# A change to a kernel

A Trainium2 kernel in raw Bass. Each change is traced through the code before it is run; then its result is given, and at the end why.

## The inputs

From the reference program:

~~~python
kernel_name = 'mk_conv_attn_hybrid_d4_conv_nchw128_r4_25f6aa'
~~~

The reference program's inputs, by name, type and shape:

~~~text
x: float32 [16, 32, 16, 16]
L0_conv_w_theta: float32 [4, 32]
L0_conv_w_phi: float32 [4, 32]
L0_conv_w_g: float32 [16, 32]
L0_conv_w_o: float32 [32, 16]
L0_conv_gamma: float32 [1]
L1_conv_gamma: float32 [32]
L1_conv_beta: float32 [32]
L1_conv_W_in: float32 [128, 32]
L1_conv_conv_w: float32 [64, 1, 4]
L1_conv_conv_b: float32 [64]
L1_conv_W_x: float32 [34, 64]
L1_conv_W_dt: float32 [64, 2]
L1_conv_b_dt: float32 [64]
L1_conv_A_log: float32 [64, 16]
L1_conv_D_skip: float32 [64]
L1_conv_W_out: float32 [32, 64]
L1_conv_W_p: float32 [32, 32]
L1_conv_b_p: float32 [32]
L1_conv_s1: float32 [1]
L1_conv_s2: float32 [1]
L2_attn_Wq: float32 [256, 32]
L2_attn_Wk: float32 [256, 32]
L2_attn_Wv: float32 [256, 32]
L2_attn_Wu: float32 [32, 256]
L2_attn_bu: float32 [32]
L2_ffn_router_w: float32 [32, 8]
L2_ffn_router_b: float32 [8]
L2_ffn_expert_w: float32 [8, 32, 32]
L2_ffn_expert_b: float32 [8, 32]
L3_attn_edge_index: int32 [2, 1048576]
L3_attn_edge_values: float32 [1048576]
L3_attn_positions: float32 [65536, 3]
L3_attn_qkv_w: float32 [32, 96]
L3_attn_qkv_b: float32 [96]
L3_attn_proj_w: float32 [32, 32]
L3_attn_proj_b: float32 [32]
L3_attn_gate_w: float32 [4, 1]
L3_attn_gate_b: float32 [4]
L3_ffn_ffn_w1: float32 [33, 19, 32, 128]
L3_ffn_ffn_b1: float32 [33, 19, 128]
L3_ffn_ffn_w2: float32 [33, 19, 128, 32]
L3_ffn_ffn_b2: float32 [33, 19, 32]
L3_ffn_wq: float32 [33, 19, 32, 32]
L3_ffn_wk: float32 [33, 19, 32, 32]
L3_ffn_wv: float32 [33, 19, 32, 32]
L3_ffn_wo: float32 [33, 19, 32, 32]
L3_ffn_attn_mask: bool [33, 19]
L3_ffn_ffn_mask: bool [33, 19]
~~~

## The kernel

This version passes the check below. Parts that the changes do not touch are left out, as marked.

~~~python
from contextlib import ExitStack
from itertools import islice
import concourse.bass as bass
from concourse import mybir
ALU = mybir.AluOpType
ACT = mybir.ActivationFunctionType
F32 = mybir.dt.float32
BF16 = mybir.dt.bfloat16
I32 = mybir.dt.int32
U32 = mybir.dt.uint32
U8 = mybir.dt.uint8
AX_X = mybir.AxisListType.X
AX_XY = mybir.AxisListType.XY
P = 128
C = 32
G = P // C
J = 4
N = 256
NT = J * N
HALF = 512
B = G * J
def broadcast_rows(ap, rows):
    return bass.AP(ap.tensor, ap.offset, [[0, rows]] + [list(x) for x in ap.ap])
def hybrid_kernel(nc, a, out):
    with ExitStack() as ctx:
        def sb(name, shape, dt=F32):
            return ctx.enter_context(nc.sbuf_tensor(name, shape, dt))
        def sem(name):
            return ctx.enter_context(nc.semaphore(name))
        ps = ctx.enter_context(nc.psum_tensor("ps", [P, 8, HALF], F32))
        def bank(k, n=1):
            return ps[:, k:k + n, :].rearrange("p a b -> p (a b)")
# ... lines 33 to 41 left out
        X = sb("X", [P, NT])
        xn = sb("xn", [P, NT])
        sq = sb("sq", [P, NT])
        rstd = sb("rstd", [P, NT])
# ... lines 46 to 66 left out
        S = 16
        PARTS = 3
        BC = PARTS * 2 * S
        w_rows = sb("w_rows", [P, 2, 2, S])
        pick_state = sb("pick_state", [BC, S, 2, 64], BF16)
        skip_diag = sb("skip_diag", [P, P])
        late = sb("late", [P, 32 * P])
        parts = late[0:BC, 0:J * HALF].bitcast(BF16)
        wout_nat = sb("wout_nat", [P, C])
        wout_t = sb("wout_t", [P, C])
        wout_m = sb("wout_m", [P, 1])
        work = sb("work", [P, 23 * NT])
        def area(at, n):
            return work[:, at * NT:(at + n) * NT]
        theta = area(0, 1)
        pool_w = area(1, 1)
        phi_bd = area(2, 1).rearrange("p (j g m) -> p j g m", j=J, g=G)
        gp_bd = area(3, 1).rearrange("p (j g m) -> p j g m", j=J, g=G)
        small = pool_w[:, 0:2 * N].rearrange("p (k j m) -> p k j m", k=2, j=J)
        pixels = lambda t, h: t[:, h * NT:(h + 1) * NT]
        att = area(4, 2)
        att_t = area(6, 2)
        vb = area(8, 1)
        mx0 = sb("mx0", [P, 32])
        sm0 = sb("sm0", [P, 32])
        rs0 = sb("rs0", [P, 32])
        TAPS = 4
        taps_in = area(21, 1)[:, 0:64 * TAPS].rearrange("p (d k) -> p d k", k=TAPS)
        w_taps = area(21, 1)[:, 256:256 + 2 * TAPS * 64].rearrange("p (v k d) -> p v k d", v=2, k=TAPS)
        skip_1 = area(21, 1)[:, 768:768 + P]
        skip_2 = area(21, 1)[:, 896:896 + P]
        u_act = area(5, 4)
        z_act = area(9, 4)
        dt_act = area(13, 4)
        dtu = area(17, 4)
        c_part = [area(1 + k, 1).bitcast(BF16)[:, 0:NT] for k in range(PARTS)]
        minus = sb("minus", [P, P], BF16)
        x1 = sb("x1", [P, J, N + TAPS - 1])
        x2 = sb("x2", [P, J, N + TAPS - 1])
        dA = sb("dA", [P, 2, NT])
        dBu = sb("dBu", [P, 2, NT])
        hst = sb("hst", [P, 2, NT])
# ... lines 109 to 117 stand in the diff
        bn6 = sb("bn6", [P, J, 6])
        bn2 = sb("bn2", [P, J, 2])
        rs4 = sb("rs4", [P, J])
        H2 = 8
        WT = N // C
        wq2 = sb("wq2", [C, H2, C])
        wk2 = sb("wk2", [C, H2, C])
        wv2 = sb("wv2", [C, H2, C])
        wu_nat = sb("wu_nat", [C, H2 * C])
        wu_t = sb("wu_t", [C, H2 * C])
        w_km = sb("w_km", [P, H2, P])
        w_vu = sb("w_vu", [P, H2 * C])
        b_u = sb("b_u", [P, 1])
        band = sb("band", [P, 3, C])
        older, upto, after = band[:, 0, :], band[:, 1, :], band[:, 2, :]
        idle_bf = sb("idle_bf", [P, HALF], BF16)
        zero_bf = sb("zero_bf", [P, P], BF16)
        qm = area(0, 8).rearrange("p (t h q) -> p t h q", h=H2, q=C)
        s2_buf = [area(8 + k, 1) for k in range(3)]
        pt_buf = [area(11 + k, 1) for k in range(2)]
        lu_buf = [area(13 + 2 * k, 2).rearrange("p (g m w q) -> p g m w q", g=G, m=WT, w=2) for k in range(2)]
        vm_buf = [area(19 + k, 1) for k in range(4)]
        PAD = C + N
        xpad = work[:, 17 * NT:17 * NT + J * PAD].rearrange("p (j t) -> p j t", t=PAD)
        UNITS = 2 * J
        SEGS = G * WT
        mx2 = sb("mx2", [P, 2, SEGS])
        sm2 = sb("sm2", [P, 2, SEGS])
        E2 = 8
        r_bd = sb("r_bd", [P, G, E2])
        e_bd = x1[:, :, :].rearrange("p j t -> p (j t)")[:, 0:NT].rearrange("p (e g c) -> p e g c", g=G, c=C)
        rb_all = sb("rb_all", [P, G, E2])
        THIRD = 3 * G * E2
        eb_bd = x2[THIRD:P, 0, 0:P]
        gate_t = area(13, 1)[THIRD:P, :]
        gate_parts = area(13, 1)[0:THIRD, 0:HALF].bitcast(BF16)
        pick_expert = area(18, 1)[0:THIRD, N:N + HALF].bitcast(BF16).rearrange("p (e g c) -> p e g c", e=E2, c=C)
        split = area(17, 1)[:, 0:3 * N // 2].bitcast(BF16).rearrange("p (t k e) -> p t k e", k=3, e=G * E2)
        rank = sb("rank", [P, E2])
        TT = 2 * J
# ... lines 158 to 180 left out
        cand_i = hC[:, 0, 0:SEG].bitcast(U32)
        cand = hC[:, 1, 0:SEG]
        k_a = hC[:, 1, SEG:2 * SEG].bitcast(I32)
        k_b = hC[:, 1, 2 * SEG:3 * SEG].bitcast(I32)
        k_key = hC[:, 1, 3 * SEG:4 * SEG].bitcast(I32)
# ... lines 186 to 202 left out
        col_hot = hC[:, 0, 0:SLOTS * C // 2].bitcast(BF16).rearrange("p (s c) -> p s c", c=C)
# ... lines 204 to 210 left out
        g_x = hC[:, 0, SLOTS * C // 2:SLOTS * C // 2 + GW].bitcast(I32)
        g_u = hC[:, 0, SLOTS * C // 2 + GW:SLOTS * C // 2 + 2 * GW]
# ... lines 213 to 244 left out
        vm3 = [flat2(hst), flat2(hC)]
        SC = G * BL * KN
        k3 = work[:, 6 * NT:6 * NT + J * BL * KN].rearrange("p (s k) -> p s k", k=KN)
        s3 = [work[:, 6 * NT + (j + 1) * SC:6 * NT + (j + 2) * SC] for j in range(J)]
# ... lines 249 to 320 left out
        gathered = sem("gathered")
# ... lines 322 to 388 left out
        act_chain = sem("act_chain")
        bd0_ready = sem("bd0_ready")
        first_ps = sem("first_ps")
        FIRST_PS = dict(theta=1, phi=2, g=3, logits=4, values=6, turned=7, out=9)
        first_sb = sem("first_sb")
        FIRST_SB = dict(theta=1, phi=2, g=3, values=4, exp=5, turned=7)
        pooled = sem("pooled")
        POOLED = dict(phi=1, phi_half=2, g=3)
        shifted0 = sem("shifted0")
        prob0 = sem("prob0")
        norm_in = sem("norm_in")
        centred = sem("centred")
        squared = sem("squared")
        variance = sem("variance")
        rstd_sb = sem("rstd_sb")
        bn_sb = sem("bn_sb")
        rs4_sb = sem("rs4_sb")
        normed = sem("normed")
        w1_dve = sem("w1_dve")
        win_sb = sem("win_sb")
        wdt_ps = sem("wdt_ps")
        x1_sb = sem("x1_sb")
        x12 = sem("x12")
        x2_sb = sem("x2_sb")
        taps_sb = sem("taps_sb")
        xz_ps = sem("xz_ps")
        uz_sb = sem("uz_sb")
        UZ = dict(u=1, z=3)
        dt_ps = sem("dt_ps")
        dt_parts = sem("dt_parts")
        dt_log = sem("dt_log")
        dt_sb = sem("dt_sb")
        dt_later = sem("dt_later")
        dtu_sb = sem("dtu_sb")
        w_rows_sb = sem("w_rows_sb")
        b_rows_ps = sem("b_rows_ps")
        b_rows_sb = sem("b_rows_sb")
        b_out = sem("b_out")
        b_in = [sem(f"b_in{k}") for k in range(4)]
        part_ps = sem("part_ps")
# ... lines 429 to 434 stand in the diff
        dbu_done = sem("dbu_done")
        scan_done = sem("scan_done")
        hc_done = sem("hc_done")
        gated = sem("gated")
        wp_ps = sem("wp_ps")
        x_new = sem("x_new")
        stored = sem("stored")
        block = ctx.enter_context(nc.Block())
        def load_w0(names):
            for g in range(G):
                r = slice(C * g, C * g + C)
                for k, name, rows in names:
                    yield nat0[C * g:C * g + rows, k, r], a["L0_conv_w_" + name]
        QUERY_KEY, VALUE = ((0, "theta", 4), (1, "phi", 4)), ((2, "g", 16),)
        def load_wo():
            for g in range(G):
                r = slice(C * g, C * g + C)
                yield nat0[r, 3, r], a["L1_conv_W_p"]
                yield wo_nat[r, C * g:C * g + 16], a["L0_conv_w_o"]
            yield gamma0[:, :], broadcast_rows(a["L0_conv_gamma"], P)
        def load_w1():
            over = lambda n, v: bass.AP(v.tensor, v.offset, [[0, n]] + [list(x) for x in v.ap])
            split = lambda n, t: t
            col = lambda v: v.rearrange("(c o) -> c o", o=1)
            for dst, name in ((ln_g, "gamma"), (ln_b, "beta"), (b_p[:, :], "b_p")):
                yield split(G, dst), over(G, col(a["L1_conv_" + name]))
            for g in range(G):
                r = slice(C * g, C * g + C)
                yield win_nat[r, :, :], a["L1_conv_W_in"].rearrange("(r e) c -> e r c", e=C)
                k = g % 2
                yield wout_nat[r, :], a["L1_conv_W_out"][:, C * k:C * k + C]
            yield taps_in.rearrange("p d k -> p (d k)"), \
                broadcast_rows(a["L1_conv_conv_w"].rearrange("d o k -> (d o k)"), P)
            yield s1[:, :], broadcast_rows(a["L1_conv_s1"], P)
            yield s2[:, :], broadcast_rows(a["L1_conv_s2"], P)
            for dst, name in ((conv_b, "conv_b"), (b_dt, "b_dt"), (d_skip, "D_skip")):
                yield split(2, dst[:, :]), over(2, col(a["L1_conv_" + name]))
            yield split(2, a_log[:, :]), over(2, a["L1_conv_A_log"])
            for v in range(2):
                r = slice(64 * v, 64 * v + 64)
# ... lines 475 to 491 left out
        n_ex = 16 * len(list(load_experts()))
# ... lines 493 to 511 left out
        n_w3 = 16 * len(list(load_w3()))
        n_w2 = 16 * len(list(load_w2()))
        n_w0 = 16 * len(list(load_w0(QUERY_KEY + VALUE)))
        n_wo = 16 * len(list(load_wo()))
        n_w1 = 16 * len(list(load_w1()))
# ... lines 517 to 569 left out
        def _(sp):
# ... lines 571 to 595 left out
            for r in range(PARTS):
                sp.wait_ge(part_round, r + 1)
                for j in range(J):
                    sp.dma_start(parts[2 * S * r:2 * S * (r + 1), j * NT:(j + 1) * NT],
                                 c_part[r][2 * S * j:2 * S * (j + 1), :]).then_inc(c_in, 16)
            sp.wait_ge(b_out, 16)
            late_weights = load_w3()
            for i in range(J * S):
                j, n = i // S, i % S
# ... lines 605 to 608 left out
                for v in range(2):
                    sp.dma_start(b_buf[i % 4][64 * v:64 * v + 64, :],
                                 broadcast_rows(b_dram[j, S * v + n, :], 64)).then_inc(b_in[i % 4], 16)
# ... lines 612 to 655 left out
        def _(pool):
# ... lines 657 to 718 left out
            for k in range(2):
                for v in range(2):
                    nc.gpsimd.tensor_scalar(w_rows[:, k, v, :], wx_t[:, 2 + k * S:2 + (k + 1) * S],
# ... lines 722 to 726 left out
            nc.gpsimd.tensor_copy(pick_state[:, :, :, :],
                                  diag[0:BC, :].rearrange("p (v n) -> p n v", v=2).unsqueeze(3)
                                  .to_broadcast([BC, S, 2, 64])).then_inc(w_rows_sb, 1)
# ... lines 730 to 744 left out
                link(nc.gpsimd.affine_select(out=upto[r, :], in_=upto[r, :], compare_op=ALU.is_ge,
                                             fill=0.0, base=0, pattern=[[1, C]], channel_multiplier=-1))
                link(nc.gpsimd.affine_select(out=after[r, :], in_=after[r, :], compare_op=ALU.is_gt,
                                             fill=0.0, base=0, pattern=[[-1, C]], channel_multiplier=1))
            pool.wait_ge(bd0_ready, 2)
            for t in (w_q3, w_k3, w_p3):
                link(nc.gpsimd.memset(t[:, :], 0.0))
            link(nc.gpsimd.memset(w_v3, 0.0))
            link(nc.gpsimd.memset(head_scale[:, :], float(C // H3) ** -0.5))
            for g in range(G):
                r = slice(C * g, C * g + C)
                link(nc.gpsimd.affine_select(out=head_scale[r, :], in_=head_scale[r, :],
                                             compare_op=ALU.is_ge, fill=0.0, base=0,
                                             pattern=[[-8, H3]], channel_multiplier=1))
                link(nc.gpsimd.affine_select(out=head_scale[r, :], in_=head_scale[r, :],
                                             compare_op=ALU.is_ge, fill=0.0, base=7,
                                             pattern=[[8, H3]], channel_multiplier=-1))
            nc.gpsimd.memset(b_v3[:, :], 0.0).then_inc(filled, 1)
            pool.wait_ge(filled, FILLED["w3"])
            nc.gpsimd.iota(rank[:, :], pattern=[[-1, E2]], base=E2, channel_multiplier=0,
                           allow_small_or_imprecise_dtypes=True).then_inc(filled, 1)
            def gather(i, done=gathered):
                nc.gpsimd.indirect_dma_start(
                    out=hit[:, i // C, 0, i % C:i % C + 1], out_offset=None,
                    in_=a["L3_attn_edge_values"].rearrange("(e o) -> e o", o=1),
                    in_offset=bass.IndirectOffsetOnAxis(ap=tab_i[:, i:i + 1], axis=0)).then_inc(done, 16)
            def state_input(i):
                j, n = i // S, i % S
                if i == 0:
                    pool.wait_ge(dtu_sb, 1)
                    pool.wait_ge(hot_used, 2)
                    pool.wait_ge(rows_sb, SLOTS // CHUNK)
                pool.wait_ge(b_in[i % 4], 32 * (i // 4 + 1))
                if i >= 2:
                    pool.wait_ge(scan_done, i - 1)
                nc.gpsimd.tensor_tensor(dBu[:, i % 2, :], dtu[:, j * NT:(j + 1) * NT], b_buf[i % 4],
                                        ALU.mult).then_inc(dbu_done, 1)
            def later_delta(j, quarter):
                r = slice(j * NT + quarter * N, j * NT + (quarter + 1) * N)
                pool.wait_ge(dt_log, j + 1)
# ... lines 785 to 790 stand in the diff
                if i + 2 < J * S:
                    state_input(i + 2)
                j, n = i // S, i % S
                if i == GATHER_STEPS[0]:
# ... lines 795 to 800 stand in the diff
            nc.gpsimd.memset(xpad[:, :, 0:C], 0.0).then_inc(filled, 1)
            def spaced_gather(i):
                pool.wait_ge(gathered, 16 * i)
                gather(i)
            for i in range(len(GATHER_STEPS), EARLY - 5):
                spaced_gather(i)
            pool.wait_ge(x_new, 2 * 2)
            pool.wait_ge(w_rows_sb, 1)
            pool.wait_ge(filled, FILLED["alone"])
            for v in range(2):
                nc.gpsimd.tensor_copy(pick_expert[:, :, 2 * v:2 * v + 2, :],
                                      pick_state[:, :, v, 0:C].rearrange("p (q e) c -> p e q c", e=E2))
            link(nc.gpsimd.memset(eb_bd, 0.0))
            nc.gpsimd.memset(e_bd, 0.0).then_inc(filled, 1)
            for i in range(EARLY - 5, EARLY):
                spaced_gather(i)
            pool.wait_ge(over_sb, 1)
            more = pool.value_load(over_i[0:1, 0:1], min_val=0, max_val=P)
            with pool.If(more > 0):
                pool.wait_ge(gathered, 16 * EARLY)
                with pool.Fori(0, EDGES // (P * GW)) as t:
                    for k, dst in ((0, g_row), (1, g_col)):
                        src = a["L3_attn_edge_index"][k, :].rearrange("(t p f) -> t p f", p=P, f=GW)
                        nc.gpsimd.dma_start(dst, src[bass.ds(t, 1), :, :].rearrange(
                            "o p f -> (o p) f")).then_inc(gen_in, 16)
                    pool.wait_ge(gen_done, t + 1)
                    pool.sem_inc(loop_passed, 1)
                pool.wait_ge(tab_dve, 2)
                for i in range(2 * C):
                    gather(i, gathered_again)
                pool.wait_ge(gathered_again, 16 * 2 * C)
            pairs = lambda s: s.rearrange("p (s k) -> p s k", k=C)
            def window_weights(u):
                pool.wait_ge(s2_scale, u + 1)
                nc.gpsimd.tensor_tensor(pairs(s2_buf[u % 3]), pairs(s2_buf[u % 3]),
                                        sm2[:, u % 2, :].unsqueeze(2).to_broadcast([P, SEGS, C]),
                                        ALU.mult).then_inc(s2_prob, 1)
            def window_bands(u):
                src = pt_buf[u % 2].rearrange("p (g m q) -> p g m q", g=G, m=WT)
                dst = lu_buf[u % 2]
                pool.wait_ge(p2_t, u + 1)
                if u >= 2:
                    pool.wait_ge(o2_ps, u - 1)
                nc.gpsimd.tensor_tensor(dst[:, :, :, 0, :], src,
                                        upto.unsqueeze(1).unsqueeze(1).to_broadcast([P, G, WT, C]), ALU.mult)
                nc.gpsimd.tensor_tensor(dst[:, :, 0:WT - 1, 1, :], src[:, :, 1:, :],
                                        after.unsqueeze(1).unsqueeze(1).to_broadcast([P, G, WT - 1, C]),
                                        ALU.mult).then_inc(p2_sb, 1)
            units_gathers = iter(range(EARLY, 2 * C))
            for u in range(UNITS):
                window_weights(u)
                if u >= 1:
                    window_bands(u - 1)
# ... lines 854 to 859 stand in the diff
            pool.wait_ge(hit_sb, 1)
            for k in range(2):
                nc.gpsimd.dma_start(bias_dram[k, :].rearrange("(s p c) -> p s c", s=2, c=C),
                                    hit[:, :, k, :]).then_inc(bias_out, 16)
            pool.wait_ge(bias_out, 32)
            for h in range(H3):
                for k, dst in ((0, wgt), (1, msk)):
                    nc.gpsimd.dma_start(dst[C * h:C * h + C, :, 0:C],
                                        bias_dram[k, :].rearrange("(b q c) -> q b c", b=BL, c=C)
                                        ).then_inc(bias_in, 16)
            pool.wait_ge(x_new, 2 * 3)
            nc.gpsimd.iota(code_base, pattern=[[-4 * NOPS, NB], [-4, NOPS]], base=4 * STEPS,
                           channel_multiplier=0, allow_small_or_imprecise_dtypes=True).then_inc(filled, 1)
            def block_weights(j):
                keys = s3[j].rearrange("p (s k) -> p s k", k=KN)
                a_ = a3[j].rearrange("p (s k) -> p s k", k=C)
                pool.wait_ge(s3_sums, j + 1)
                nc.gpsimd.tensor_tensor(a_, keys[:, :, 0:C], mx3[:, j, :].unsqueeze(2)
                                        .to_broadcast([P, G * BL, C]), ALU.add).then_inc(a3_node, 1)
                pool.wait_ge(a3_node, j + 1)
                nc.gpsimd.tensor_tensor(a_, a_, sm3[:, j, :].unsqueeze(2).to_broadcast([P, G * BL, C]),
                                        ALU.mult).then_inc(a3_sb, 1)
            for j in range(J - 1):
                block_weights(j)
        @block.scalar
        def _(act):
            def edge_floats(c):
                act.wait_ge(dma_e[c], 32)
                last = nc.scalar.activation(e_key[c], e_row[c], ACT.Copy, scale=-65536.0)
                if c > 0:
                    last = nc.scalar.activation(e_col[c].bitcast(F32), e_col[c], ACT.Copy)
                last.then_inc(row_sb, 1)
            act.wait_ge(filled, FILLED["nat"])
            for dst, src in load_w0(QUERY_KEY):
                nc.scalar.dma_start(dst, src).then_inc(dma_w0, 16)
            edge_floats(0)
            act.wait_ge(first_ps, FIRST_PS["theta"])
            nc.scalar.activation(theta, bank(0, 2), ACT.Copy).then_inc(first_sb, 1)
            act.wait_ge(filled, FILLED["bd"])
            for k, dst, groups in ((0, phi_bd, 2), (1, gp_bd, G)):
                act.wait_ge(pooled, POOLED["g" if k else "phi"])
                for g in range(groups):
                    r = slice(C * g, C * g + C)
                    last = nc.scalar.activation(dst[r, :, g, :], small[r, k, :, :], ACT.Copy)
# ... lines 904 to 906 left out
            nc.scalar.activation(vb, bank(0, 2), ACT.Copy).then_inc(first_sb, 1)
# ... lines 908 to 910 left out
            for h in range(2):
                act.wait_ge(first_ps, FIRST_PS["turned"] + h)
                nc.scalar.activation(pixels(att_t, h), bank(2 * h, 2), ACT.Copy).then_inc(first_sb, 1)
# ... lines 914 to 922 left out
            def norm_square(k, h):
                act.wait_ge(centred, 2 * k - 1 + h)
                nc.scalar.activation(sq[:, half(h)], bank(h), ACT.Square).then_inc(squared, 1)
# ... lines 926 to 947 left out
            def gate_input(q):
                part, jp = q // 2, q % 2
                dst = (u_act, z_act)[part][:, 2 * jp * NT:2 * (jp + 1) * NT].rearrange("p (j g t) -> p g j t", j=2, g=G)
# ... lines 951 to 963 left out
            def delta_parts(j):
                r = slice(j * NT, (j + 1) * NT)
# ... lines 966 to 971 left out
            def delta_log(j):
                r = slice(j * NT, (j + 1) * NT)
                act.wait_ge(dt_parts, j + 1)
                link(nc.scalar.activation(dt_act[:, r], dt_act[:, r], ACT.Exp, scale=-1.0))
                nc.scalar.activation(dt_act[:, r], dt_act[:, r], ACT.Ln, bias=1.0).then_inc(dt_log, 1)
            def round_part(r):
                act.wait_ge(part_ps, r + 1)
                nc.scalar.activation(c_part[r], bank(6, 2), ACT.Copy).then_inc(part_round, 1)
            delta_parts(0)
            delta_parts(1)
            delta_log(0)
            act.wait_ge(b_rows_ps, 1)
            nc.scalar.activation(b_rows, bank(4, 2), ACT.Copy).then_inc(b_rows_sb, 1)
            round_part(0)
            delta_parts(2)
            round_part(1)
            delta_parts(3)
            round_part(2)
            for j in range(1, J):
                delta_log(j)
            def state_decay(i):
                j, n = i // S, i % S
                if i == 0:
                    act.wait_ge(dA_zero, 1)
                    act.wait_ge(dt_sb, 1)
                elif n == 0:
                    act.wait_ge(dt_later, 4 * j)
                if i >= 2:
                    act.wait_ge(scan_done, i - 1)
                src = dt_act[:, j * NT:(j + 1) * NT].rearrange("p (b t) -> p b t", t=N)
                dst = dA_ps[i % 2].rearrange("p (b t) -> p b t", t=N)
                nc.scalar.activation(dst[:, :, 1:], src[:, :, 1:], ACT.Exp,
                                     scale=a_neg[:, n:n + 1]).then_inc(dA_sb, 1)
            state_decay(0)
            state_decay(1)
            act.wait_ge(planes_ps, 1)
            for k in range(2):
                last = nc.scalar.activation(planes[:, 2 * k:2 * k + 2, :], plane_pair(k), ACT.Copy)
            last.then_inc(planes_sb, 1)
            act.wait_ge(b_out, 16)
            act.wait_ge(planes_t, 1)
# ... lines 1013 to 1020 stand in the diff
            for g in range(G):
                r = slice(C * g, C * g + C)
                nc.scalar.activation(w_km[r, :, r], bank(6)[r, 0:H2 * C].rearrange("p (h c) -> p h c", c=C),
                                     ACT.Copy, scale=float(C) ** -0.5)
            nc.scalar.activation(w_vu[:, :], bank(7)[:, 0:H2 * C], ACT.Copy).then_inc(w2_sb, 1)
            norm_steps(3, eps5)
            def first_queries(h):
                act.wait_ge(qm_ps, h + 1)
                nc.scalar.activation(qm[:, 0:2 * WT, h, :], bank(4 + h).rearrange("p (t q) -> p t q", q=C),
                                     ACT.Copy).then_inc(qm_sb, 1)
            def query_pair(k):
                h, i = QM_PAIRS[k]
                act.wait_ge(qm_ps, 4 + k + 1)
                nc.scalar.activation(qm[:, 2 * WT * i:2 * WT * (i + 1), h:h + 2, :].rearrange("p t h q -> p h t q"),
                                     bank(6, 2).rearrange("p (h t q) -> p h t q", h=2, q=C),
                                     ACT.Copy).then_inc(qm_sb, 1)
            def window_keys(u):
                act.wait_ge(s2_ps, u + 1)
                if u >= 3:
                    act.wait_ge(p2_t, u - 2)
                nc.scalar.activation(s2_buf[u % 3].rearrange("p (s k) -> p s k", k=C),
                                     bank(0, 4).rearrange("p (s w k) -> p s w k", w=2, k=C)[:, :, 1, :],
                                     ACT.Copy).then_inc(s2_copied, 1)
            for h in range(4):
                first_queries(h)
            window_keys(0)
            for u in range(UNITS):
                if u < 3:
                    query_pair(2 * u)
                act.wait_ge(s2_shifted, u + 1)
                nc.scalar.activation(s2_buf[u % 3], s2_buf[u % 3], ACT.Exp).then_inc(s2_exp, 1)
                if u < UNITS - 1:
                    window_keys(u + 1)
                if u < 3:
                    query_pair(2 * u + 1)
            norm_steps(4, eps5)
            act.wait_ge(lg_shifted, 1)
            nc.scalar.activation(gate[:, :, :], gate[:, :, :], ACT.Exp).then_inc(lg_exp, 1)
            for h in range(2):
                act.wait_ge(gate_ps, h + 1)
                nc.scalar.activation(gate_parts[:, half(h)], bank(h)[0:THIRD, :], ACT.Copy,
                                     scale=-1.0).then_inc(gate_copied, 1)
            nc.scalar.activation(gate_t, bank(0, 2)[THIRD:P, :], ACT.Copy).then_inc(gate_copied, 1)
            norm_steps(5, eps5)
            act.wait_ge(dma_w3, n_w3)
            link(nc.scalar.activation(b_qh[:, :], head_scale[:, :], ACT.Copy, scale=b_q3[:, :]))
# ... lines 1067 to 1080 left out
            def block_out(j):
                act.wait_ge(o3_ps, j + 1)
                nc.scalar.activation(o3[:, j * N:(j + 1) * N], bank(4 + j % 2)[:, 0:N],
                                     ACT.Copy).then_inc(o3_sb, 1)
# ... lines 1085 to 1096 left out
            with ExitStack() as nest:
                i = every_step(nest, act, active)
                code, attends, feeds = step_flags(act, active)
                with act.If(attends > 0):
                    hold(act, attn_pe, ATTN_PE * i + 1)
                    nc.scalar.activation(q4, bank(0, 2), ACT.Copy).then_inc(attn_act, 1)
                    hold(act, attn_pe, ATTN_PE * i + 2)
                    nc.scalar.activation(v4.rearrange("p (g t) -> p g t", g=G), ps[:, 4:8, 0:N],
                                         ACT.Copy).then_inc(attn_act, 1)
# ... lines 1106 to 1114 left out
                    nc.scalar.activation(y4, bank(2, 2), ACT.Copy).then_inc(attn_act, 1)
                with act.Else():
                    act.sem_inc(attn_act, ATTN_ACT)
                with act.If(feeds > 0):
                    hold(act, dma_b1, 16 * i + 16)
                    for g in range(2):
                        hold(act, ffn_pe, FFN_PE * i + g + 1)
                        nc.scalar.activation(hid[:, g * NT:(g + 1) * NT], bank(2 * g, 2), ACT.Relu,
# ... lines 1123 to 1132 left out
        def _(dve):
            link = chained(dve, dve_chain)
            V = nc.vector
            EH = NT
# ... lines 1137 to 1287 left out
                for k in range(k3_ - 2, -1, -1):
                    link(V.scalar_tensor_tensor(number, number, float(1 << SYMBOL), symbols[:, :, k, :],
                                                ALU.mult, ALU.add))
                link(V.tensor_tensor(number, number, base.unsqueeze(2).to_broadcast([P, G, 2 * C]), ALU.add))
                link(V.scalar_tensor_tensor(number, weights, 0.0, number, ALU.is_gt, ALU.mult))
                return V.tensor_reduce(dst, number.rearrange("p g c -> p c g"), AX_X, ALU.max)
            sort_slots(k_key.bitcast(F32), SLOTS // 8, link)
            link(V.tensor_reduce(over[:, 0:1], cand.rearrange("p (s e) -> p s e", e=8)[:, :, 7:8]
                                 .rearrange("p s e -> p (s e)"), AX_X, ALU.max))
            link(V.tensor_scalar(over[:, 0:1], over[:, 0:1], FAR, None, ALU.add))
            link(V.tensor_reduce(over[:, 1:2], k_key.bitcast(F32), AX_X, ALU.max))
            link(V.tensor_tensor(over[:, 0:1], over[:, 0:1], over[:, 1:2], ALU.max))
            link(V.tensor_scalar(over[:, 0:1], over[:, 0:1], 0.0, None, ALU.is_gt))
            link(V.tensor_scalar(weight[:, :], weight[:, :], 23, None, ALU.logical_shift_left))
            slot_fields(SLOTS, p_base[:, 0:1], link).then_inc(cols_sb, 1)
            dve.wait_ge(cols_sb, 1)
            for q in range(SLOTS // CHUNK):
                if q >= 2:
                    dve.wait_ge(hot_used, q - 1)
                if q < 2:
                    weigh_planes(V, q % 2, q)
                    hot_rows(q % 2, q).then_inc(rows_sb, 1)
                else:
                    dve.wait_ge(dt_log, 1)
                    V.tensor_tensor(dt_act[:, 0:NT], dt_act[:, 0:NT], dtu[:, 0:NT], ALU.add).then_inc(dt_sb, 1)
                    dve.wait_ge(dt_sb, 1)
                    V.tensor_tensor(dtu[:, 0:NT], dt_act[:, 0:NT], u_act[:, 0:NT], ALU.mult).then_inc(dtu_sb, 1)
                    dve.wait_ge(dt_parts, J)
                    dve.wait_ge(b_rows_sb, 1)
                    V.memset(dA_ps[0][:, 0:NT:N], 0.0)
                    V.memset(dA_ps[1][:, 0:NT:N], 0.0).then_inc(dA_zero, 1)
                    hot_rows(q % 2, q).then_inc(rows_sb, 1)
                    weigh_planes(V, q % 2, q).then_inc(rows_sb, 1)
            def state_scan(i):
                k = i % 2
                dve.wait_ge(dbu_done, i + 1)
                dve.wait_ge(dA_sb, i + 1)
                if i == 1:
                    dve.wait_ge(planes_ps, 1)
                if i == 2:
# ... lines 1328 to 1333 stand in the diff
                r = slice(j * NT, (j + 1) * NT)
                dve.wait_ge(y_ps, S * (j + 1))
                V.tensor_tensor(z_act[:, r], z_act[:, r], bank(6, 2), ALU.mult).then_inc(gated, 1)
            state_scan(0)
            for i in range(J * S):
                j, n = i // S, i % S
                k = i % 2
                if i + 1 < J * S:
                    state_scan(i + 1)
                if i == 0:
                    dve.wait_ge(turned_sb, 1)
                    V.tensor_copy(over_i[:, :], bank(7)[0:1, HALF - 1:HALF]).then_inc(over_sb, 1)
                dve.wait_ge(scan_done, i + 1)
# ... lines 1347 to 1353 stand in the diff
                if n == 0 and j > 0:
                    gate_group(j - 1)
            gate_group(J - 1)
            dve.wait_ge(dma_w2, n_w2)
            V.transpose(wu_t[:, :], wu_nat[:, :]).then_inc(wu_ready, 1)
            for h in range(2):
                link(norm_half(2, h, xn))
                V.tensor_scalar(xn[:, half(h)], xn[:, half(h)], ln_g, ln_b, ALU.mult,
                                ALU.add).then_inc(normed, 1)
            for h in range(2):
                dve.wait_ge(wp_ps, h + 1)
                V.scalar_tensor_tensor(X[:, half(h)], bank(4 + h), b_p[:, :], X[:, half(h)], ALU.add,
                                       ALU.add).then_inc(x_new, 1)
            more = dve.value_load(over_i[0:1, 0:1], min_val=0, max_val=P)
            with dve.If(more > 0):
                flink = chained(dve, gen_frame)
                dve.wait_ge(gathered, 16 * EARLY)
                flink(V.memset(tab[:, :], 0.0))
                GEN = 45
                with dve.Fori(0, EDGES // (P * GW)) as t:
                    inside = [0]
                    def glink(ins):
                        inside[0] += 1
                        ins.then_inc(gen_chain, 1)
                        dve.wait_ge(gen_chain, GEN * t + inside[0])
                        dve.sem_inc(loop_passed, 1)
                    dve.wait_ge(gen_in, 32 * t + 32)
                    glink(V.tensor_tensor(g_x, g_row, g_col, ALU.bitwise_xor))
                    glink(V.scalar_tensor_tensor(g_u, g_x, 8.0, g_row, ALU.mult, ALU.max))
                    glink(V.scalar_tensor_tensor(k_b[:, 0:GW], g_row, float(C), g_x, ALU.mult, ALU.add))
                    glink(V.tensor_scalar(k_b[:, 0:GW], k_b[:, 0:GW], CELLS - 1, 13, ALU.bitwise_and,
                                          ALU.logical_shift_left))
                    glink(V.tensor_copy(k_a[:, 0:GW], rows_at[:, 0:GW]))
                    glink(V.tensor_tensor(k_b[:, 0:GW], k_b[:, 0:GW], k_a[:, 0:GW], ALU.bitwise_or))
                    glink(V.tensor_scalar(k_a[:, 0:GW], g_u, float(N), -1.0, ALU.is_lt, ALU.mult))
                    glink(V.tensor_scalar(k_b[:, 0:GW], k_b[:, 0:GW], 1 << 30, None, ALU.bitwise_or))
                    glink(V.tensor_tensor(k_key[:, 0:GW], k_b[:, 0:GW], k_a[:, 0:GW], ALU.bitwise_and))
                    sort_slots(k_key[:, 0:GW].bitcast(F32), GW // 8, glink)
                    glink(slot_fields(GW, p_base[:, 1:2], glink))
                    hot_rows(0, 0)
# ... lines 1394 to 1628 left out
            with ExitStack() as nest:
# ... lines 1630 to 1659 left out
                with dve.If(feeds > 0):
                    hold(dve, dma_b1, 16 * i + 16)
                    for g in range(2, G):
                        hold(dve, ffn_pe, FFN_PE * i + g + 1)
                        V.tensor_scalar(hid[:, g * NT:(g + 1) * NT], bank(2 * g, 2), b1_4, 0.0, ALU.add,
# ... lines 1665 to 1687 left out
        def _(pe):
# ... lines 1689 to 1750 left out
            def channel_variance(k):
                for h in range(2):
                    pe.wait_ge(squared, 2 * k - 1 + h)
                    one_half(2, averager[:, :], sq, h).then_inc(variance, 1)
# ... lines 1755 to 1807 left out
            for j in range(J):
                if j % 2 == 0:
                    pe.wait_ge(uz_sb, UZ["z"] + j // 2)
                both_halves((4, 6, 0, 2)[j], w_dt[:, :], u_act[:, j * NT:(j + 1) * NT]).then_inc(dt_ps, 1)
            def state_rows(k, at):
                for h in range(2):
                    for j in range(J):
                        last = T.matmul(bank(at + h)[2 * S * j:2 * S * (j + 1), :],
                                        w_rows[:, k, :, :].rearrange("p v n -> p (v n)"),
                                        u_act[:, j * NT + h * HALF:j * NT + (h + 1) * HALF], start=True,
# ... lines 1818 to 1821 left out
                for h in range(2):
                    last = T.matmul(bank(6 + h), minus[:, :], c_part[r - 1][:, half(h)], start=False,
                                    stop=r == PARTS - 1, skip_group_check=True)
                last.then_inc(part_ps, 1)
            pe.wait_ge(dt_parts, 1)
            state_rows(0, 4).then_inc(b_rows_ps, 1)
            pe.wait_ge(dt_parts, 2)
            state_rows(1, 6).then_inc(part_ps, 1)
            for r in range(1, PARTS):
                part_left(r)
            pe.wait_ge(dt_parts, J)
            pe.wait_ge(part_round, PARTS)
            clear_planes()
            pe.wait_ge(cols_sb, 1)
            T.matmul(bank(7)[0:1, HALF - 1:HALF], over[:, 0:1], one_col[:, :], start=True, stop=True,
                     skip_group_check=True)
            def take_chunk(q):
                ends = q == SLOTS // CHUNK - 1
                pe.wait_ge(rows_sb, q + 2 if ends else q + 1)
                put_chunk(q % 2, ends).then_inc(planes_ps if ends else hot_used, 1)
            for q in range(SLOTS // CHUNK):
                take_chunk(q)
            pe.wait_ge(planes_sb, 1)
            turn_planes().then_inc(planes_t, 1)
            def spread_c(i):
                j, n = i // S, i % S
                if i == 0:
                    pe.wait_ge(c_in, 16 * PARTS * J)
                    pe.wait_ge(turned_sb, 1)
                for h in range(2):
                    last = T.matmul(bank(2 + h), pick_state[:, n, :, :].rearrange("p v i -> p (v i)"),
                                    parts[:, j * NT + h * HALF:j * NT + (h + 1) * HALF],
                                    start=True, stop=True)
                last.then_inc(c_ps, 1)
            def add_state(i):
                j, n = i // S, i % S
                if n == 0:
                    if j > 0:
                        pe.wait_ge(gated, j)
                    for h in range(2):
# ... lines 1862 to 1867 stand in the diff
                last.then_inc(y_ps, 1)
# ... lines 1869 to 1874 stand in the diff
            pe.wait_ge(scan_done, J * S - 1)
            for h in range(2):
                for w, src in ((skip_1, x1), (skip_2, x2)):
                    T.matmul(bank(h), w, src[:, 2 * h:2 * h + 2, TAPS - 1:], start=(src is x1), stop=False,
                             skip_group_check=True)
            add_state(J * S - 1)
            pe.wait_ge(gated, J)
            for b in range(B):
                j, g = b // G, b % G
                last = T.matmul(bank(j // 2)[C * g:C * g + C, N * (j % 2):N * (j % 2) + N], wout_t[:, :],
                                z_act[:, b * N:(b + 1) * N], start=False, stop=True, skip_group_check=True)
                if b % 8 == 7:
                    last.then_inc(centred, 1)
            channel_variance(2)
            pe.wait_ge(dma_w2, n_w2)
            pe.wait_ge(wu_ready, 1)
            for h in range(H2):
                for g in range(G):
                    r = slice(C * g, C * g + C)
                    T.matmul(bank(6)[r, C * h:C * h + C], wq2[:, h, :], wk2[:, h, :], start=True, stop=True)
                    last = T.matmul(bank(7)[r, C * h:C * h + C], wv2[:, h, :], wu_t[:, C * h:C * h + C],
                                    start=True, stop=True)
            last.then_inc(w2_ps, 1)
            for h in range(2):
                pe.wait_ge(normed, h + 1)
                one_half(4, bd0[:, 3, :], xn, h).then_inc(wp_ps, 1)
            def stream_norm(k, news, free):
                for h in range(2):
                    pe.wait_ge(x_new, 2 * news - 1 + h)
                    one_half(0, centerer[:, :], X, h).then_inc(centred, 1)
                keep_warm(1, free)
                for h in range(2):
                    pe.wait_ge(squared, 2 * k - 1 + h)
                    one_half(2, averager[:, :], sq, h).then_inc(variance, 1)
                keep_warm(6, free)
            pe.wait_ge(over_sb, 1)
            more = pe.value_load(over_i[0:1, 0:1], min_val=0, max_val=P)
            with pe.If(more > 0):
                pe.wait_ge(w2_sb, 1)
                with pe.Fori(0, EDGES // (P * GW)) as t:
# ... lines 1915 to 2094 left out
            def last_variance(h):
                pe.wait_ge(squared, 2 * 6 - 1 + h)
                one_half(2, averager[:, :], sq, h).then_inc(variance, 1)
# ... lines 2098 to 2117 left out
            with ExitStack() as nest:
# ... lines 2119 to 2160 left out
                with pe.If(feeds > 0):
# ... lines 2162 to 2173 left out
                    for g in (0, 2, 1, 3):
# ... lines 2175 to 2178 left out
                        for h in range(2):
                            last = T.matmul(bank(h)[C * g:C * g + C, :], w2_4,
                                            hid[:, g * NT + h * HALF:g * NT + (h + 1) * HALF],
# ... lines 2182 to 2219 left out
~~~

## The check

Each version is built for the chip and then run in the instruction-level simulator with its race detector on. The run must end, and the outputs must be finite and agree with the reference within bounds. A version can fail by a data race, a semaphore race, a deadlock, NaN or inf, wrong values, a read of memory that it has not written, or a refusal by the build. The simulator fills memory that was never written with NaN and refuses most reads of bytes that still belong to an earlier tile.

## Change 1, to the kernel above

~~~diff
--- before.py
+++ after.py
@@ -109,9 +109,11 @@
         h_buf = [hst[:, 1, :], hst[:, 0, :], area(22, 1)]
         hC = sb("hC", [P, 2, NT])
         b_sb = sb("b_sb", [P, 2, NT])
-        EARLY = 2 * C - 11
-        GATHER_STEPS = [4, 5, 7, 8, 10, 11, 13, 14, 15] + \
-            [S * j + n for j in (1, 2) for n in range(14) if n % 3] + list(range(3 * S, J * S))
+        EARLY = 2 * C - 24
+        GATHER_STEPS = list(range(5, J * S, 2))
+        SHARE_STEPS = list(range(6, J * S, 2))
+        POOL_COLS = (128, 128, 128, 224)
+        c_sb = [sq[:, k * 256:(k + 1) * 256] for k in range(3)]
         b_buf = [b_sb[:, 0, :], area(4, 1), dA[:, 0, :], dA[:, 1, :]]
         b_rows = area(0, 1)
         b_dram = nc.dram_tensor("b_rows_all", [J, 2 * S, NT], F32, kind="Internal").ap()
@@ -429,6 +431,8 @@
         part_round = sem("part_round")
         c_in = sem("c_in")
         c_ps = sem("c_ps")
+        c_copied = sem("c_copied")
+        hc_pool = sem("hc_pool")
         y_ps = sem("y_ps")
         dA_zero = sem("dA_zero")
         dA_sb = sem("dA_sb")
@@ -785,6 +789,14 @@
                 nc.gpsimd.tensor_tensor(dt_act[:, r], dt_act[:, r], dtu[:, r], ALU.add).then_inc(dt_later, 1)
                 pool.wait_ge(dt_later, 4 * (j - 1) + quarter + 1)
                 link(nc.gpsimd.tensor_tensor(dtu[:, r], dt_act[:, r], u_act[:, r], ALU.mult))
+            def state_share(i):
+                k = SHARE_STEPS.index(i)
+                w = POOL_COLS[i // S]
+                pool.wait_ge(scan_done, i + 1)
+                pool.wait_ge(c_copied, k + 1)
+                pool.wait_ge(y_ps, i - 1)
+                nc.gpsimd.tensor_tensor(hC[:, i % 2, NT - w:], h_buf[i % 3][:, NT - w:], c_sb[k % 3][:, 0:w],
+                                        ALU.mult).then_inc(hc_pool, 1)
             state_input(0)
             state_input(1)
             for i in range(J * S):
@@ -795,6 +807,8 @@
                     pool.wait_ge(tab_dve, 1)
                 if i in GATHER_STEPS:
                     gather(GATHER_STEPS.index(i))
+                if i in SHARE_STEPS:
+                    state_share(i)
                 if j + 1 < J and n % 3 == 0 and n < 12:
                     later_delta(j + 1, n // 3)
             assert J * S == 2 * C
@@ -854,6 +868,9 @@
                 for i in islice(units_gathers, 2 if u % 3 == 1 else 1):
                     gather(i)
             window_bands(UNITS - 1)
+            for i in units_gathers:
+                pool.wait_ge(gathered, 16 * (i - 1))
+                gather(i)
             pool.wait_ge(gathered, 16 * 2 * C)
             nc.gpsimd.tensor_tensor(hit[:, :, 0, :], hit[:, :, 0, :], hit[:, :, 1, :],
                                     ALU.mult).then_inc(hit_sb, 1)
@@ -1013,8 +1030,17 @@
             for k in range(2):
                 last = nc.scalar.activation(turned[:, 2 * k:2 * k + 2, :], plane_pair(k), ACT.Copy)
             last.then_inc(turned_sb, 1)
+            def state_out(i):
+                k = SHARE_STEPS.index(i)
+                w = POOL_COLS[i // S]
+                act.wait_ge(c_ps, i + 1)
+                if k >= 3:
+                    act.wait_ge(hc_pool, k - 2)
+                nc.scalar.activation(c_sb[k % 3][:, 0:w], bank(2, 2)[:, NT - w:], ACT.Copy).then_inc(c_copied, 1)
             for i in range(2, J * S):
                 state_decay(i)
+                if i - 1 in SHARE_STEPS:
+                    state_out(i - 1)
             norm_steps(2, eps5)
             act.wait_ge(w2_ps, 1)
             act.wait_ge(filled, FILLED["w2"])
@@ -1328,6 +1354,8 @@
                     dve.wait_ge(planes_t, 1)
                 if i >= 3:
                     dve.wait_ge(hc_done, i - 2)
+                if i - 3 in SHARE_STEPS:
+                    dve.wait_ge(hc_pool, SHARE_STEPS.index(i - 3) + 1)
                 V.tensor_tensor_scan(h_buf[i % 3], dA_ps[k], dBu[:, k, :], 0.0, ALU.mult,
                                      ALU.add).then_inc(scan_done, 1)
             def gate_group(j):
@@ -1347,7 +1375,9 @@
                 dve.wait_ge(c_ps, i + 1)
                 if i >= 2:
                     dve.wait_ge(y_ps, i - 1)
-                V.tensor_tensor(hC[:, k, :], h_buf[i % 3], bank(2, 2), ALU.mult).then_inc(hc_done, 1)
+                cols = NT - POOL_COLS[j] if i in SHARE_STEPS else NT
+                V.tensor_tensor(hC[:, k, 0:cols], h_buf[i % 3][:, 0:cols], bank(2, 2)[:, 0:cols],
+                                ALU.mult).then_inc(hc_done, 1)
                 if i == 1:
                     link(planes_to_table(tab[:, :], g_base[:, 0, :], link, turned, table_at))
                     table_indices(link).then_inc(tab_dve, 1)
@@ -1862,6 +1892,8 @@
                         T.matmul(bank(6 + h), skip_diag[:, :],
                                  u_act[:, j * NT + h * HALF:j * NT + (h + 1) * HALF], start=True, stop=False)
                 pe.wait_ge(hc_done, i + 1)
+                if i in SHARE_STEPS:
+                    pe.wait_ge(hc_pool, SHARE_STEPS.index(i) + 1)
                 for h in range(2):
                     last = T.matmul(bank(6 + h), ident[:, :], hC[:, i % 2, h * HALF:(h + 1) * HALF],
                                     start=False, stop=(n == S - 1))
@@ -1869,6 +1901,8 @@
             for i in range(J * S):
                 if i >= 1:
                     pe.wait_ge(hc_done, i)
+                if i - 1 in SHARE_STEPS:
+                    pe.wait_ge(c_copied, SHARE_STEPS.index(i - 1) + 1)
                 spread_c(i)
                 if i >= 1:
                     add_state(i - 1)
~~~

### Trace

**1. The hunks.**
- Hunk 1: `EARLY` goes 53 → 40. `GATHER_STEPS` becomes 5, 7, ..., 63 (30 entries) and `SHARE_STEPS` is 6, 8, ..., 62 (29 entries). `POOL_COLS` and three `c_sb` slices of `sq` are new.
- Hunk 2: semaphores `c_copied` and `hc_pool`.
- Hunk 3: `state_share` on Pool reads `h_buf` and `c_sb` and writes the tail of `hC`.
- Hunk 4: its call.
- Hunk 5: a tail loop of gathers with `pool.wait_ge(gathered, 16 * (i - 1))`.
- Hunk 6: `state_out` on ACT copies the tail of banks 2 and 3 into `c_sb`.
- Hunk 7: the scan waits for `hc_pool`.
- Hunk 8: DVE computes only the leading columns.
- Hunk 9: PE waits for `hc_pool` before the sum.
- Hunk 10: PE waits for `c_copied` before `spread_c`.

**2. Shapes and legality.** For j=0..2, w=128: DVE covers 0:896 and Pool 896:1024. For j=3, w=224: 0:800 and 800:1024. Each `c_sb` slice is 256 wide, so 224 fits, and the three end at column 768 of 1024. Pool's operands `hC`, `h_buf` and `c_sb` are all SBUF (`h_buf` is `hst` or `area(22, 1)`). The Trainium skill says GpSimd cannot touch PSUM, and the ACT copy is what respects that. DVE has one PSUM input. No SBUF is added.

**3. Is `c_sb` written before it is read, and not overwritten early?** ACT runs `state_decay(7)`, then `state_out(6)` with k=0: wait `c_ps` 7, copy, `c_copied` 1. Pool at i=6 waits `c_copied` 1. For k=3 (i=12) ACT waits `hc_pool` 1, which is Pool's read of slot 0. The last trip, i=63, calls `state_out(62)` with k=28 and waits `hc_pool` 26; slot 1 was last used by k=25. This closes.

**4. Is `sq` free?** PE read it in `channel_variance(1)` before any `spread_c`, and ACT's `c_ps` wait follows on PE. Afterwards `norm_square(2, h)` waits `centred` 3 and 4. PE posts those after `add_state(62)`, which waited `hc_pool` 29. Ordered. Any alias of `sq` would be in lines left out.

**5. `hC` and `h_buf`.** Pool at i=6 waits `y_ps` 5, so `add_state(4)` has read slot 0. PE's `add_state(6)` waits `hc_done` 7 and `hc_pool` 1, so both halves exist. `state_scan(9)` overwrites `h_buf[0]`, which step 6 used, and waits `hc_done` 7 and `hc_pool` 1. At the end, scan 63 covers share step 60, and step 62 is covered by PE's wait for 29. Pool's read of `h_buf[i % 3]` follows `scan_done` i+1. This closes.

**6. Banks 2 and 3 against PE.** `spread_c(7)` waits `hc_done` 7 and `c_copied` 1, so both readers of step 6 are finished. At i=63 it waits `c_copied` 29. No PE write meets a reader.

**7. Do DVE and ACT meet in a bank?** At i=6 DVE reads `bank(2, 2)[:, 0:896]`, reaching bank 3 columns 0:384. ACT reads bank 3 columns 384:512. Both wait only for `c_ps` 7, and neither waits for the other. The Trainium skill's PSUM page says that a ScalarE read with a VectorE read in one bank and quadrant collides on the chip even on disjoint columns. No byte is written by either, so an ordinary data-race rule has nothing to report. Whether the detector counts two reads is not settled by the printed lines. This remains open as a possible bank conflict.

**8. Deadlock?**
- Pool step 6: `state_input(8)` needs `scan_done` 7; `state_share(6)` needs `scan_done` 7, `c_copied` 1 and `y_ps` 5.
- DVE issues scan 6 while at i=5; it needs `dbu_done` 7, given at Pool step 4.
- PE trip 6 issues `spread_c(6)` after `hc_done` 6, and `add_state(4)` ran in trip 5.
- ACT needs `scan_done` 6 for decay 7.
- DVE's scan 9 needs `hc_pool` 1 and `dbu_done` 10 (Pool step 7), both after share 6, which needs nothing past scan 6.
- Middle trip 16: decay 17 sits before `state_out(16)` and needs only `scan_done` 16. Decay 16 needs `dt_later` 4, posted at Pool steps 0, 3, 6 and 9.
- Last: share 62 needs `scan_done` 63 and `y_ps` 61; both come without it.

No cycle.

**9. Gather counts.** Thirty gathers run in the scan loop (indices 0..29), the first at i=5 behind `tab_dve` 1. `range(30, 35)` gives 5 and `range(35, 40)` gives 5, making `EARLY` = 40. Each `spaced_gather(i)` waits 16·i with exactly i issued. `pool.wait_ge(gathered, 16 * EARLY)` and DVE's twin ask for 640 with 40 issued. `units_gathers` covers 40..63. The units take 2 at u=1, 4, 7 and 1 at the other five: 11, indices 40..50. The tail loop issues 51..63. The total is 64, and the final wait 16·64 is complete. Every `hit` column is filled.

**10. The tail loop's waits.** At i=51, gathers 0..50 are issued, with maximum 816. Gathers 40..50 went out with no printed wait on `gathered` between them. The loop waits for 16·50 = 800, one DMA short of what is in flight. Which increments meet 800? At i=52 it waits for 816 with 832 issued; the earlier wait proved only 800. Gathers 50 and 51 may both be in flight, and 816 can be reached by either or by parts of both. The Trainium skill's DMA page says a DMA's engines post +1 each as they finish, that two DMAs in flight sharing one semaphore can fill each other's counts, and that one queue does not order completions. So this wait can be met by different increments, and it repeats to i=63 (992 awaited, 1008 issued).

**11. Does any other wait excuse that form?** `b_in` is split over four semaphores and waited at 32 per round; `gen_in` is waited at 32t+32 after both loads; `bias_out` at 32 after both stores; `gathered` at 16·i with i issued. These are full counts. The tail wait is the only printed one that is deliberately one DMA short. No data hangs on it, since the full 1024 wait precedes the use of `hit`. Values therefore stay right, and the fault is of the semaphore kind only.

**12. Weighing.** The state split is well ordered, with right shapes and values. Two faults are left. The ACT and DVE reads of bank 3 (step 7) come earlier, but they are read against read and may not be reported. The partial wait on `gathered` (steps 10 and 11) is present on every schedule, as a wait that unordered DMA increments can satisfy. The forecast is that the semaphore race is reported. The riskiest new access if it passes is ACT's `bank(2, 2)[:, NT - w:]` read, closed against PE by `pe.wait_ge(c_copied, ...)`.

Verdict before the run: it fails with a semaphore race (chance of passing: 40 in 100).

### Result

The version failed with a data race.

~~~text
PsumBankConflict: PSUM bank conflict (core 0): DVE READ(ps) and the earlier Activation READ(ps) both use PSUM bank 3, partitions 0-31, and nothing orders them: the earlier instruction is Activation instruction #88 and engine DVE is only synchronized with Activation instructions through #87.
Prior Instruction I-1768 : ACT Activation wait:S[c_ps]>=7 out=[dt.float32@sq_set:[[1024, 128], [1, 128]]] in=[dt.float32@ps_set+1920:[[4096, 128], [1, 128]], 0, 1, 0] func=ActivationFunctionType.Copy  update:S[c_copied]++1
Current Instruction I-2784 : DVE TensorTensor wait:S[y_ps]>=5 out=[dt.float32@hC_set:[[2048, 128], [1, 896]]] in=[dt.float32@hst_set+1024:[[2048, 128], [1, 896]], dt.float32@ps_set+1024:[[4096, 128], [1, 896]]] op=AluOpType.mult  update:S[hc_done]++1
~~~

## Trying a fix

Step 7 found the pair: ACT #88, after `c_ps` 7, reads bank 3, and DVE's 896-column read, after `y_ps` 5, knows only #87. DVE needs `c_copied` first. Step 10's partial wait on `gathered` is a separate fault, mended too by waiting for every issued gather.

~~~diff
--- before.py
+++ after.py
@@ -870,5 +870,5 @@
             window_bands(UNITS - 1)
             for i in units_gathers:
-                pool.wait_ge(gathered, 16 * (i - 1))
+                pool.wait_ge(gathered, 16 * i)
                 gather(i)
             pool.wait_ge(gathered, 16 * 2 * C)
@@ -1376,4 +1376,6 @@
                 if i >= 2:
                     dve.wait_ge(y_ps, i - 1)
+                if i in SHARE_STEPS:
+                    dve.wait_ge(c_copied, SHARE_STEPS.index(i) + 1)
                 cols = NT - POOL_COLS[j] if i in SHARE_STEPS else NT
                 V.tensor_tensor(hC[:, k, 0:cols], h_buf[i % 3][:, 0:cols], bank(2, 2)[:, 0:cols],
~~~

DVE's read of step i now follows ACT's copy, and the next copy follows `hc_done` through PE's `spread_c`, so both directions are ordered. ACT's copy needs decay i+1 and scans that DVE issued earlier, plus an older `hc_pool`, so no cycle appears. The tail waits count every issued gather. The remaining risk is an alias of `sq` or `hit` in left-out lines, which is modest. Chance of passing: 84 in 100.

The patched version passed the check.

The run confirms that the DVE wait on `c_copied` closes the conflict; the patched version was not run on a chip. The patch cures the fault and gives up the overlap of ACT's copy with DVE's product on the 29 share steps. Making ACT wait for `hc_done` before its copy would order the same pair; that was not run. The tail hunk, `pool.wait_ge(gathered, 16 * i)`, was not tested alone, so the runs do not show whether the check demands it. It leaves no two tail gathers in flight together.

## Why change 1 failed

Two engines may not use one PSUM bank and partition quadrant with nothing to order them, even for two reads of disjoint columns. The check's message and the Trainium skill's PSUM page both give this rule. Before the change DVE was the only reader of banks 2 and 3 in the state loop, and `c_ps` and `hc_done` ordered it against PE. A chip would be harmed whenever the reads overlap: that page measures a collision error and mostly wrong data.

The trace in hindsight. Step 7 found the exact pair and columns but left it open, assuming that two reads might not be reported. The PSUM page that the step itself cited puts the pair at fault, since it counts reads against reads. Step 12 then ranked the later `gathered` wait above it, although `state_out(6)` comes long before the tail loop. Its sentence that the state split is well ordered, with right values, was false: ACT's copy and DVE's product belong to that split, nothing ordered them, and on a chip colliding reads can return wrong data.

Step 7 also says both engines wait only for `c_ps` 7. DVE waits for `scan_done` 7 and `y_ps` 5 too, though neither orders it after the copy. Step 6, "No PE write meets a reader", checked only PE against the readers.

The second fault, in steps 10 and 11, recounts correctly: `16 * (i - 1)` asks for 800 with 816 issued, and nothing orders the uncounted gather after the wait or after the increments that it counts. Whether the check would report it was not run, as the failing run stopped at the bank conflict. The patched version does not have it.

To carry over. When a change gives a second engine an access to a PSUM tile, work out which banks each engine's columns reach. Wherever two engines share a bank and quadrant, their accesses must be ordered, by a wait between them or through another engine's waits, even if both only read and the columns are disjoint.
